# A change to a kernel

A Trainium2 kernel in raw Bass. Each change is traced through the code before it is run; then its result is given, and at the end why.

## The inputs

The reference program's inputs, by name, type and shape:

~~~text
x: float32 [6250, 256]
src: int32 [100000]
dst: int32 [100000]
L0_gnn_W: float32 [256, 256]
L0_gnn_a_l: float32 [1, 4, 64]
L0_gnn_a_r: float32 [1, 4, 64]
L0_ffn_W_gat: float32 [256, 16]
L0_ffn_att_src: float32 [4, 4]
L0_ffn_att_dst: float32 [4, 4]
L0_ffn_b_gat: float32 [16]
L0_ffn_ln_gamma: float32 [16]
L0_ffn_ln_beta: float32 [16]
L0_ffn_W1: float32 [4, 256, 512]
L0_ffn_b1: float32 [4, 512]
L0_ffn_W2: float32 [4, 512, 256]
L0_ffn_b2: float32 [4, 256]
L0_ffn_edge_index: int32 [2, 131072]
~~~

## The kernel

This version passes the check below. Parts that the changes do not touch are left out, as marked.

~~~python
import numpy as np
from contextlib import ExitStack
import concourse.bass as bass
from concourse import mybir
from concourse.alu_op_type import AluOpType as ALU
F32 = mybir.dt.float32
F16 = mybir.dt.float16
BF16 = mybir.dt.bfloat16
I32 = mybir.dt.int32
F32R = mybir.dt.float32r
ACT = mybir.ActivationFunctionType
AX_X = mybir.AxisListType.X
P = 128
LANE_BITS = 7
# ... lines 15 to 36 left out
    def wait(self, value=None):
        self.eng.wait_ge(self.sem, self.base + self.n if value is None else value)
    def enter(self, r, per_round):
        self.before, self.per_round = self.base + self.n, per_round
# ... lines 41 to 54 left out
SLOT_BITS = 17
SLOTS = 1 << (SLOT_BITS - LANE_BITS)
# ... lines 57 to 65 left out
def runs_of(bits, *layouts):
    out = []
    for b in sorted(bits, key=layouts[0].get, reverse=True):
        steps = [lay[b] for lay in layouts]
# ... lines 70 to 74 left out
def pairs(buf, offset, dims):
# ... lines 76 to 94 left out
class Sort:
    def __init__(self, nc, sems, q, ctx, tag, edges, key_dram, val_dram, n_nodes, c, psum):
        def sb(name, s, dt=F32):
            return ctx.enter_context(nc.sbuf_tensor(f"{tag}_{name}", s, dt))
        def sem(name):
            return sems.new(f"{tag}_{name}")
        self.rows = max(p for p in range(1, P + 1) if edges % p == 0 and edges // p <= SLOTS)
# ... lines 102 to 105 left out
        self.buf = [sb("code", [P, SLOTS]), sb("spare", [P, SLOTS])]
# ... lines 107 to 109 left out
        self.s_over, self.s_back, self.s_turned, self.s_half = sem("over"), sem("back"), sem("turned"), sem("half")
# ... lines 111 to 114 left out
    def codes(self, v):
# ... lines 116 to 132 left out
    def short_levels(self, v, levels, after=None):
# ... lines 134 to 147 left out
    def high_stages(self, v, k):
        n = k - SHORT - 1
        d, cur = k if k < SLOT_BITS else None, None
        for a in range(k - 1, LANE_BITS - 1, -1):
            to = (a + LANE_BITS + 1) % 2
            dst = topped(TURNED, k) if a > LANE_BITS else layout(*cut_bits(k), *kept_bits(k))
            if cur is None:
# ... lines 155 to 157 left out
                v.wait_ge(self.s_turned, 4 * n + 2)
# ... lines 159 to 166 left out
    def low_stages(self, v, k):
        n = k - SHORT - 1
        d, lay, top = k if k < SLOT_BITS else None, layout(*range(LANE_BITS), *cut_bits(k)), cut_bits(k)[-1]
        for value in range(2):
            one, _, low, high = exchange_views(self.psum, lay, self.buf[0], lay, LANE_BITS - 1, d, (top, value))
            v.wait_ge(self.s_turned, 4 * n + 3 + value)
# ... lines 173 to 179 left out
    def copy_over(self, a, n):
        a.wait_ge(self.s_turned, n * 4 + 1)
        a.activation(self.half[:, :], self.psum[:, SLOTS // 2:SLOTS], ACT.Copy).then_inc(self.s_half, 1)
    def copy_back(self, a, n):
        for value in range(2):
            a.wait_ge(self.s_turned, n * 4 + (3 + value))
            bank = self.psum[:, value * SLOTS // 2:(value + 1) * SLOTS // 2].rearrange("p (c b i) -> p c b i", b=2, i=P // 2)
            a.activation(self.half[:, value * SLOTS // 4:(value + 1) * SLOTS // 4].rearrange("p (c i) -> p c i", i=P // 2),
                         bank[:, :, 1, :], ACT.Copy).then_inc(self.s_half, 1)
    def turn_over(self, pe, n):
        pe.wait_ge(self.s_over, n + 1)
        for at in range(8):
            e = (at + 4) % 8
            last = pe.transpose(self.psum[:, e * P:(e + 1) * P], self.buf[0][:, e * P:(e + 1) * P], self.c["ident"][:, :])
            if at % 4 == 3:
                last.then_inc(self.s_turned, 1)
    def turn_back(self, pe, n):
        pe.wait_ge(self.s_back, n + 1)
        for e in range(8):
            last = pe.transpose(self.psum[:, e * P:(e + 1) * P], pairs(self.buf[1], e, [(8, P)]), self.c["ident"][:, :])
            if e % 4 == 3:
                last.then_inc(self.s_turned, 1)
# ... lines 202 to 205 left out
    def tensor(self, pe, first):
        with pe.Fori(first, LONG) as n:
            self.turn_over(pe, n)
            self.turn_back(pe, n)
class RunIndex:
    def __init__(self, nc, ctx, tag, J, n_tiles):
        def sb(name, s, dt=F32):
            return ctx.enter_context(nc.sbuf_tensor(f"{tag}_{name}", s, dt))
        T = n_tiles
        self.J, self.T = J, T
        self.col, self.newrun = sb("col", [P, J], I32), sb("newrun", [P, J], BF16)
# ... lines 217 to 220 left out
class RankTiles:
    def __init__(self, nc, ctx, n_tiles, psum):
        def sb(name, s, dt=F32):
            return ctx.enter_context(nc.sbuf_tensor(f"rank_{name}", s, dt))
# ... lines 225 to 230 left out
        self.n, self.many = sb("n", [P, T, 2]), sb("many", [P, T])
        self.first, self.last = sb("first", [P, T + 1]), sb("last", [P, T])
# ... lines 233 to 341 left out
class Runs:
    def __init__(self, sems, q, tag, index, order, tiles, c, iota):
        assert index.J == SLOTS and order.rows == P and order.cols == SLOTS
        self.index, self.J, self.q, self.c, self.code = index, index.J, q, c, order.out
# ... lines 346 to 352 left out
    def load_prior(self, a):
        a.wait_ge(self.s_sorted, self.sorted)
        for lo, hi in EVENLY:
            a.dma_start(self.prior[lo + 1:hi + 1, :].bitcast(F32), self.code[lo:hi, :]).then_inc(self.s_prior, 16)
        a.wait_ge(self.s_blank_next, 1)
        a.dma_start(self.next[0:P - 1, :], self.code[1:P, 0:1]).then_inc(self.s_prior, 16)
    def read(self, v):
        J, c, x = self.J, self.c, self.index
        code = self.code[:, :].bitcast(I32)
# ... lines 362 to 412 left out
class Spread:
    def __init__(self, nc, sems, q, ctx, tag, runs, own, own_table, width):
        def sb(name, s, dt=F32):
            return ctx.enter_context(nc.sbuf_tensor(f"{tag}_{name}", s, dt))
        def sem(name):
            return sems.new(f"{tag}_{name}")
        J = runs.J
# ... lines 420 to 459 left out
class Attend:
    RING = 3
    def __init__(self, nc, top, q, ctx, tag, runs, own_edge, carry, table, D, unit, picked):
        def sb(name, s, dt=F32):
            return ctx.enter_context(nc.sbuf_tensor(f"{tag}_{name}", s, dt))
        def sem(name):
            return top.new(f"{tag}_{name}")
        J, U, W = runs.J, unit, D + 2 * HEADS
        assert J % U == 0
        self.runs, self.own_edge, self.table, self.D, self.U, self.W, self.J = runs, own_edge, table, D, U, W, J
        self.units, self.F, self.picked = J // U, D // HEADS, picked
        self.sums = nc.dram_tensor(f"{tag}_sums", [P * J + 1, W], F32, kind="Internal").ap()
        self.nothing, self.s_nothing, self.s_blank = sb("nothing", [1, W]), sem("nothing"), sem("nothing_made")
# ... lines 473 to 480 left out
    def gpsimd(self, g):
        U, TW = self.U, self.D + HEADS
# ... lines 483 to 490 left out
    def sync(self, sp):
        U, rows = self.U, P * self.J
# ... lines 493 to 495 left out
        for u in range(self.units):
            z = u % self.RING
            sp.wait_ge(self.s_scanned, u + 1)
            sp.dma_start(sums[:, u * U:(u + 1) * U, :], self.ring[z][:, :, :]).then_inc(self.s_stored[z], 16)
        for z in range(self.RING):
            sp.wait_ge(self.s_stored[z], 16 * len(range(z, self.units, self.RING)))
        sp.wait_ge(self.s_nothing, 16)
    def begin_vector(self, v):
        U, q = self.U, self.q
# ... lines 505 to 510 left out
    def scores(self, v, u):
        U, D, F, W, runs, q = self.U, self.D, self.F, self.W, self.runs, self.q
        rows, z = self.ring[u % self.RING], u % self.RING
        high, prior = self.high[u % 2], self.high[1 - u % 2]
        new = runs.newrun[:, u * U:(u + 1) * U]
        v.wait_ge(self.s_rows[z], 16 * sum(U - self.picked[i] for i in range(z, u + 1, self.RING)))
# ... lines 517 to 523 left out
        for h in range(HEADS):
            q.step(v.tensor_tensor_scan(high[:, h, 1:U + 1], new, self.score[:, h, :], prior[:, h, U:U + 1],
                                        ALU.add, ALU.max))
        q.wait()
        q.step(v.tensor_tensor(self.drop[:, 1, :, :], high[:, :, 0:U],
                               new.unsqueeze(1).to_broadcast([P, HEADS, U]), ALU.add))
        q.step(v.tensor_tensor(self.drop[:, 0, :, :], self.score[:, :, :], high[:, :, 1:U + 1], ALU.subtract))
        q.wait()
        q.step(v.tensor_tensor(self.drop[:, 1, :, :], self.drop[:, 1, :, :], high[:, :, 1:U + 1], ALU.subtract))
        q.wait()
        v.sem_inc(self.s_drop, 1)
        q.step(v.tensor_copy(rows[:, :, D + HEADS:W], high[:, :, 1:U + 1].rearrange("p h u -> p u h")))
# ... lines 536 to 538 left out
    def weigh_first(self, v, u):
        U, D, F, q = self.U, self.D, self.F, self.q
        rows = self.ring[u % self.RING]
# ... lines 542 to 545 left out
        for a in range(0, U, step):
            b = min(a + step, U)
# ... lines 548 to 557 left out
        rows, decay = self.ring[u % self.RING], self.factor[:, 1, :, :]
# ... lines 559 to 561 left out
    def weigh_second(self, v, u):
        q, rows = self.q, self.ring[u % self.RING]
        q.eng = v
        self.scan(v, u, self.D // 4, self.D)
        q.wait()
        v.tensor_copy(self.carry[:, :], rows[:, self.U - 1, :]).then_inc(self.s_scanned, 1)
        v.wait_ge(self.s_scanned, u + 1)
    def exponents(self, a, u):
        a.wait_ge(self.s_drop, u + 1)
        a.activation(self.factor[:, :, :, :], self.drop[:, :, :, :], ACT.Exp).then_inc(self.s_exp, 1)
# ... lines 572 to 578 stand in the diff
        def sem(name):
            return ctx.enter_context(nc.semaphore(f"pick_{name}"))
# ... lines 581 to 590 stand in the diff
        self.ps_rows = [ctx.enter_context(nc.psum_tensor(f"pick_rows{i}", [P, 512], F32)) for i in range(self.BANKS)]
        self.s_att, self.s_code, self.s_turned, self.s_codes = sem("att"), sem("code"), sem("turned"), sem("codes")
        self.s_node, self.s_hot = sem("node"), sem("hot")
        self.s_kept, self.s_done = sem("kept"), sem("done")
    def place(self, nc, ctx, temps):
        def sb(name, s, dt=F32):
            return ctx.enter_context(nc.sbuf_tensor(f"pick_{name}", s, dt))
        n, S, D = self.n, self.SPAN, self.D
        self.table = sb("table", [P, 2, self.G, S * D], F32R)
        self.hot = [sb(f"hot{z}", [P, self.G, self.COLS * P], F32R) for z in range(2)]
        self.prod, self.tile = sb("prod", [P, 2, D, S]), sb("tile", [P, n])
        self.code, self.whole, self.node, self.group = [temps[:, i * n:(i + 1) * n] for i in range(4)]
    def load(self, sp):
        sp.dma_start(self.att[:, :], self.att_dram.partition_broadcast(P)).then_inc(self.s_att, 16)
    def codes_vector(self, v):
        q, n, U, D, S, G = self.q, self.n, self.U, self.D, self.SPAN, self.G
        q.eng = v
        def do(ins):
            q.step(ins)
            q.wait()
        col = self.runs.col[:, :].rearrange("p (u k) -> p u k", k=U)
        whole, node = self.whole.bitcast(I32), self.node.bitcast(I32)
# ... lines 613 to 622 stand in the diff
        q.step(v.tensor_copy(self.code, node))
        q.wait()
        do(v.tensor_scalar(self.group, self.tile[:, :], float(S), None, ALU.is_ge))
        for g in range(2, G):
            do(v.scalar_tensor_tensor(out=self.group, in0=self.tile[:, :], scalar=float(g * S), in1=self.group,
# ... lines 628 to 630 left out
        q.step(v.scalar_tensor_tensor(out=self.code, in0=self.group, scalar=float(P), in1=self.code,
                                      op0=ALU.mult, op1=ALU.add))
        q.step(v.memset(self.codes, 0.0))
        q.step(v.tensor_copy(self.first[:, :], self.c["ident"][:, 0:self.ROUND]))
# ... lines 635 to 638 left out
    def table_vector(self, v, spare):
        q, T, D, S, G = self.q, self.T, self.D, self.SPAN, self.G
# ... lines 641 to 645 left out
        rest = spare[:, 0:size].rearrange("p (g d s) -> p g d s", g=G, s=S)
        whole, high = spare[:, 0:size], spare[:, size:2 * size]
        q.step(v.memset(rest[:, G - 1, :, :], 0.0))
        q.wait()
        for g in range(G):
            lo, hi = g * S, min((g + 1) * S, T)
            q.step(v.tensor_copy(rest[:, g, :, 0:hi - lo], self.rows[:, lo:hi, 0:D].rearrange("p t d -> p d t")))
# ... lines 653 to 655 left out
        q.step(v.tensor_tensor(self.table[:, 1, :, :].rearrange("p g n -> p (g n)"), whole, high, ALU.subtract))
        q.wait()
        v.sem_inc(self.s_kept, self.BANKS)
        v.wait_ge(self.s_att, 16)
        v.wait_ge(self.s_node, 1)
# ... lines 661 to 681 stand in the diff
            last = pe.matmul(self.ps_node[:, k * P:(k + 1) * P], self.first[:, row:row + 1].to_broadcast([P, P]),
                             self.codes[:, bass.ds(at, P)], start=True, stop=True)
        return last
    def tensor(self, pe, r, slot):
        G, per = self.G, self.ROUND // self.COLS
        i, half = divmod(slot, 2)
        if half == 0:
            pe.wait_ge(self.s_hot, r * (per * G) + (i + 1) * G)
            self.nodes(pe, r * P + (i + 1) // per * P, (i + 1) % per)
        for k in range(2):
            pe.wait_ge(self.s_kept, r * self.ROUND + (slot * 2 + k + 1))
            last = self.column(pe, self.ps_rows[k], i % 2, half * 2 + k)
        return last
    def column(self, pe, bank, z, k):
        S, G, D = self.SPAN, self.G, self.D
# ... lines 697 to 705 left out
    def slots(self, s):
        first = s + s // 4
        return range(first, first + 1 + (s % 4 == 3))
    def take(self, v, slot):
        S, D = self.SPAN, self.D
        tiles = self.c["iota16"][:, 0:S].unsqueeze(1).to_broadcast([P, D, S])
        for k in range(2):
            n = slot * 2 + k
            v.scalar_tensor_tensor(out=self.prod[:, k, :, :], in0=tiles, scalar=self.tile[:, n:n + 1],
                                   in1=self.ps_rows[k][:, 0:S * D].rearrange("p (d s) -> p d s", d=D),
                                   op0=ALU.is_equal, op1=ALU.mult).then_inc(self.s_kept, 1)
    def put(self, v, att, slot):
        q, D = self.q, self.D
        q.eng = v
        chunk, half = divmod(slot, 2)
        u, first, many, i = self.chunk[chunk]
        rows = att.ring[u % att.RING]
        if half == 0 and chunk + 1 < self.chunks:
            self.hots(v, chunk + 1)
        at = first + i * self.COLS + 2 * half
        if i == 0 and half == 0 and u >= att.RING:
            v.wait_ge(att.s_stored[u % att.RING], 16 * (u // att.RING))
        v.wait_ge(self.s_kept, self.BANKS + slot * 2 + 2)
        q.step(v.tensor_reduce(rows[:, at:at + 2, 0:D], self.prod[:, :, :, :], AX_X, ALU.add))
        q.wait()
        if half and (i + 1) * self.COLS == many:
            space = self.prod[:, :, :, :].rearrange("p k d s -> p (k d s)")[:, 0:many * D]
            q.step(v.tensor_tensor(space.rearrange("p (n d) -> p n d", d=D), rows[:, first:first + many, 0:D],
                                   self.att[:, :].unsqueeze(1).to_broadcast([P, many, D]), ALU.mult))
            q.wait()
            q.step(v.tensor_reduce(rows[:, first:first + many, D:D + HEADS],
                                   space.rearrange("p (n h f) -> p n h f", n=many, h=HEADS), AX_X, ALU.add))
            q.wait()
    def end_vector(self, v):
        v.sem_inc(self.s_done, 1)
class Collect:
    SPACE = (3 + 4 * HEADS) * P
    def __init__(self, nc, top, q, ctx, tag, runs, att, acc, c, space, psum=None, stored=(), patches=None, mended=None):
        def sb(name, s, dt=F32):
            return ctx.enter_context(nc.sbuf_tensor(f"{tag}_{name}", s, dt))
        def sem(name):
            return top.new(f"{tag}_{name}")
        def ps(name):
            return ctx.enter_context(nc.psum_tensor(f"{tag}_{name}", [P, 512], F32))
        self.runs, self.att, self.acc, self.c, self.stored = runs, att, acc, c, stored
        self.patches, self.mended = patches, mended
        W = att.W
# ... lines 753 to 762 left out
        self.s_share, self.s_linked, self.s_turn, self.s_turned = sem("share"), sem("linked"), sem("turn"), sem("turned")
        self.s_sum, self.s_tail, self.s_two, self.s_scale = sem("sum"), sem("tail"), sem("two"), sem("scale")
        self.s_fixed, self.s_put, self.s_blank = sem("fixed"), sem("put"), sem("blank")
# ... lines 766 to 768 left out
        runs, att = self.runs, self.att
# ... lines 770 to 792 left out
        att, runs, c, D, q = self.att, self.runs, self.c, self.att.D, self.q
# ... lines 794 to 805 left out
        att, runs, c, D, F, W = self.att, self.runs, self.c, self.att.D, self.att.F, self.att.W
# ... lines 807 to 853 left out
    def scalar(self, a):
# ... lines 855 to 857 left out
        a.activation(self.shareT[:, :, :], self.ps_turn[:, 0:HEADS * P].rearrange("p (h q) -> p h q", h=HEADS), ACT.Copy)\
            .then_inc(self.s_turned, 1)
        a.wait_ge(self.s_two, 1)
        a.activation(self.scale[:, :, :], self.two[:, :, :], ACT.Exp).then_inc(self.s_scale, 1)
    def tensor(self, pe):
        att, c, D, F = self.att, self.c, self.att.D, self.att.F
        pe.wait_ge(self.s_spread, 1)
        for h in range(HEADS):
            pe.matmul(self.ps_high[:, h * P:(h + 1) * P], c["ones"][:, :], self.spread[:, h, :], start=True, stop=True)
        pe.matmul(self.ps_row[:, 0:P], c["ones"][:, :], self.spread[:, HEADS, :], start=True, stop=True)\
            .then_inc(self.s_seen, 1)
        pe.wait_ge(self.s_linked, 1)
        for h in range(HEADS):
            last = pe.transpose(self.ps_turn[:, h * P:(h + 1) * P], self.share[:, h, :], c["ident"][:, :])
        last.then_inc(self.s_turn, 1)
        pe.wait_ge(self.s_turned, 1)
        for h in range(HEADS):
            pe.matmul(self.ps_sum[:, h * F:(h + 1) * F], self.shareT[:, h, :], att.carry[:, h * F:(h + 1) * F],
                      start=True, stop=True)
            last = pe.matmul(self.ps_sum[:, D + h:D + h + 1], self.shareT[:, h, :], att.carry[:, D + h:D + h + 1],
                             start=True, stop=True)
        last.then_inc(self.s_sum, 1)
class Join(Collect):
    def __init__(self, nc, top, q, ctx, tag, runs, att, acc, c, space, hot):
        super().__init__(nc, top, q, ctx, tag, runs, att, acc, c, space)
        T, D = runs.T, att.D
        def sb(name, s):
            return ctx.enter_context(nc.sbuf_tensor(f"{tag}_{name}", s, F32))
# ... lines 886 to 889 left out
        self.pairs = [(i, min(i + 2, BATCH)) for i in range(0, BATCH, 2)]
# ... lines 891 to 910 left out
    def divided(self, v):
        D, F = self.att.D, self.att.F
# ... lines 913 to 922 left out
        (lo, hi), D = self.pairs[b], self.att.D
# ... lines 924 to 926 left out
        (lo, hi), D = self.pairs[b], self.att.D
# ... lines 928 to 931 left out
class Normalise:
    def tiles(self, nc, ctx, sems, tag, q, c, x_dram, w_dram, own_dram, far_dram, n_tiles):
        def sb(name, s, dt=F32):
            return ctx.enter_context(nc.sbuf_tensor(f"{tag}_{name}", s, dt))
        def sem(name):
            return sems.new(f"{tag}_{name}")
        T, D, DIM = n_tiles, w_dram.shape[1], x_dram.shape[1]
        K = DIM // P
# ... lines 940 to 1025 left out
class First(Normalise):
    AFTER_STAGE = {6: 0, 17: 1, 27: 2, 38: 3}
    AHEAD, BESIDE = 28, ((1, 4), (2, 4), (3, 4), (3, 2))
    def __init__(self, nc, sems, q, ctx, c, x_dram, w_dram, own_dram, far_dram, own, table, own_table):
        sb, sem = self.tiles(nc, ctx, sems, "np1", q, c, x_dram, w_dram, own_dram, far_dram, own.shape[1])
        def ps(name):
            return ctx.enter_context(nc.psum_tensor(f"np1_{name}", [P, 512], F32))
        self.own, self.table, self.own_table = own, table, own_table
        self.xnT, self.rows = sb("xnT", [P, 2, self.K, P]), sb("rows", [P, 2, BATCH, self.D + 2 * HEADS])
# ... lines 1035 to 1067 left out
    def figures(self, a, g, i):
# ... lines 1069 to 1071 left out
        for n in (2 * i, 2 * i + 1):
            t, done = g * BATCH + n % BATCH, g * 2 * BATCH + n
            if n == BATCH:
                a.wait_ge(self.s_sum, done)
                a.activation(self.negative[:, at], self.total[:, at], ACT.Copy, scale=-1.0 / self.DIM).then_inc(self.s_negative, 1)
# ... lines 1077 to 1094 left out
    def step_scalar(self, a, t):
# ... lines 1096 to 1100 left out
        if 1 <= t <= self.T:
# ... lines 1102 to 1104 left out
            a.activation(self.xnT[:, (t - 1) % 2, :, :],
                         self.psT[(t - 1) % 2][:, 0:K * P].rearrange("p (k n) -> p k n", k=K), ACT.Copy).then_inc(self.s_xnT, 1)
# ... lines 1107 to 1125 left out
    def project_tensor(self, pe, t):
        W = self.D + 2 * HEADS
# ... lines 1128 to 1134 left out
    def steps(self, level):
# ... lines 1136 to 1138 left out
class Middle(Normalise):
    EARLY = 4
    def __init__(self, nc, sems, q, ctx, c, col, x_dram, x_mid, w_dram, own_dram, far_dram, xnT, rows, table, own_table):
        sb, sem = self.tiles(nc, ctx, sems, "mid", q, c, x_dram, w_dram, own_dram, far_dram, col.runs.T)
        def ps(name):
            return ctx.enter_context(nc.psum_tensor(f"mid_{name}", [P, 512], F32))
        self.col, self.acc, self.x_mid = col, col.acc, x_mid
        self.xnT, self.rows, self.table, self.own_table = xnT, rows, table, own_table
# ... lines 1147 to 1149 left out
    def store(self, sp, ffn):
        TW = self.D + HEADS
# ... lines 1152 to 1170 left out
    def vector(self, v):
        q, D1, F = self.q, self.col.att.D, self.col.att.F
        q.eng = v
        for g in range(self.batches):
# ... lines 1175 to 1188 left out
            for i, (lo, hi) in enumerate(self.col.pairs):
                v.wait_ge(self.col.s_base, g * len(self.col.pairs) + i + 1)
# ... lines 1191 to 1195 left out
    def scalar(self, a):
        K, TW = self.K, self.D + HEADS
        def keep(t):
            a.wait_ge(self.s_pt, t + 1)
            a.activation(self.xnT[:, :, t * P:(t + 1) * P], self.psT[t % 2][:, 0:K * P].rearrange("p (k n) -> p k n", k=K),
                         ACT.Copy).then_inc(self.s_xnT, 1)
# ... lines 1202 to 1217 left out
    def tensor(self, pe):
        K, W, col = self.K, self.D + 2 * HEADS, self.col
        self.wait_x(pe, 0)
        for b in range(len(col.banks) - 1):
            col.base(pe, 0, b, self.x)
        pe.wait_ge(col.s_hot, 1)
        pe.wait_ge(col.s_even, 1)
        for b in range(len(col.banks)):
            if b == len(col.banks) - 1:
                col.base(pe, 0, b, self.x)
            col.fixed(pe, 0, b)
        pe.wait_ge(self.s_wcat, 1)
        def bases(g, some):
            if g < self.batches:
                if some[0] == 0:
                    self.wait_x(pe, g)
                    pe.wait_ge(col.s_hot, g + 1)
                    pe.wait_ge(self.s_added, g)
                for b in some:
                    col.base(pe, g, b, self.x)
                    col.fixed(pe, g, b)
        def project(t):
            g, i = t // BATCH, t % BATCH
            pe.wait_ge(self.s_xnT, t + 1)
            if i == 0 and g >= 2:
                pe.wait_ge(self.s_rows, g - 1)
            for k in range(K):
                last = pe.matmul(self.psH[g % 2][:, i * W:(i + 1) * W], self.xnT[:, k, t * P:(t + 1) * P], self.w[:, k, :],
                                 start=(k == 0), stop=(k == K - 1))
            if i == BATCH - 1:
                last.then_inc(self.s_ph, 1)
        for t in range(self.T):
            g, i = divmod(t, BATCH)
            if i == 0:
                bases(g + 1, range(0, 2))
            self.turn(pe, t)
            if i in (0, 2):
                bases(g + 1, range(2 + i // 2, 3 + i // 2))
            if t % BATCH:
                project(t - 1)
            if t % BATCH == BATCH - 1:
                project(t)
class Experts:
    BT, LAG = 7, 5
    HALVES = ((0, 4), (4, 7))
    PAIRS = ((0, 2), (2, 4), (4, 6), (6, 7))
    def __init__(self, nc, ctx, xnT, w1_dram, b1_dram, w2_dram, b2_dram, n_tiles):
        E, DIM, HID = w1_dram.shape
        self.E, self.DIM, self.HID, self.K, self.FT = E, DIM, HID, DIM // P, HID // P
        self.xnT, self.w1_dram, self.b1_dram, self.w2_dram, self.b2_dram = xnT, w1_dram, b1_dram, w2_dram, b2_dram
        self.rounds = n_tiles // self.BT
        assert n_tiles % self.BT == 0 and E % 2 == 0
        def sb(name, s, dt=F32):
            return ctx.enter_context(nc.sbuf_tensor(f"ffn_{name}", s, dt))
        def sem(name):
            return ctx.enter_context(nc.semaphore(f"ffn_{name}"))
        self.b1 = sb("b1", [P, E * self.FT])
        self.b2 = sb("b2", [P, E, DIM])
        self.products = nc.dram_tensor("products", [self.rounds, P, E, self.BT, DIM], F32, kind="Internal").ap()
        self.psH = [ctx.enter_context(nc.psum_tensor(f"ffn_psH{i}", [P, 512], F32)) for i in range(2)]
        self.psY = [ctx.enter_context(nc.psum_tensor(f"ffn_psY{i}", [P, 512], F32)) for i in range(2)]
        self.STEPS = E * self.FT
        self.steps = self.rounds * self.STEPS
        assert self.FT == len(self.PAIRS)
        self.s_w, self.s_step, self.s_hidden, self.s_hid, self.s_prod = sem("w"), sem("step"), sem("hidden"), sem("hid_made"), sem("prod")
# ... lines 1283 to 1291 left out
    def load_first(self, sp):
        E, K = self.E, self.K
# ... lines 1294 to 1298 left out
    def load_second(self, sp):
        E = self.E
# ... lines 1301 to 1304 left out
    def hidden(self, pe, r, s):
        FT, K, BT, HID, half = self.FT, self.K, self.BT, self.HID, self.BT * P // 2
        e, f = divmod(s, FT)
        for part in range(2):
            pe.wait_ge(self.s_hid, r * (2 * self.STEPS) + (2 * s + part + 1))
# ... lines 1310 to 1314 left out
    def product(self, pe, r, n):
        FT, DIM = self.FT, self.DIM
        e, j = divmod(n % self.STEPS, FT)
        lo, hi = self.PAIRS[j]
        pe.wait_ge(self.s_prod, r * self.STEPS + (n + 1))
        for t in range(lo, hi):
            for f in range(FT):
                last = pe.matmul(self.psY[j % 2][:, (t - lo) * DIM:(t - lo + 1) * DIM],
                                 self.hid[:, e % 2, f, t * P:(t + 1) * P], self.w2[:, e * FT + f, :],
                                 start=(f == 0), stop=(f == FT - 1))
        return last
    def tensor(self, pe, pick):
        def picks(r, slot):
            pick.tensor(pe, r, slot).then_inc(self.s_step, 1)
        pe.wait_ge(self.s_w, 16 * (self.K + 1))
        for s in range(self.STEPS):
            slots = pick.slots(s)
            if s == self.LAG:
                pe.wait_ge(self.s_w2, 16)
            if s >= self.LAG:
                self.product(pe, 0, s - self.LAG)
            for slot in slots[:-1]:
                picks(0, slot)
            self.hidden(pe, 0, s).then_inc(self.s_hidden, 1)
            picks(0, slots[-1])
        with pe.Fori(1, self.rounds) as r:
            for s in range(self.STEPS):
                slots = pick.slots(s)
                self.product(pe, r, s - self.LAG)
                picks(r, slots[0])
                self.hidden(pe, r, s).then_inc(self.s_hidden, 1)
                for slot in slots[1:]:
                    picks(r, slot)
# ... lines 1348 to 1354 stand in the diff
            a.sem_inc(s_kept, 16)
        a.wait_ge(self.s_w, 16 * (self.K + 1))
        for r in range(self.rounds):
            for s in range(self.STEPS):
                self.activate(a, r, s)
                if r or s > self.LAG:
                    self.store(a, r, s - self.LAG - 1)
                beside(r * self.STEPS + s)
    def activate(self, a, r, s):
        half = self.BT * P // 2
        e, f = divmod(s, self.FT)
        a.wait_ge(self.s_hidden, r * self.STEPS + (s + 1))
# ... lines 1367 to 1369 left out
    def store(self, a, r, n):
        e, j = divmod(n % self.STEPS, self.FT)
        if j % 2:
            (lo, hi), s_kept = self.HALVES[j // 2], self.s_kept[j // 2]
            a.wait_ge(self.s_prod, r * self.STEPS + (n + 3))
            a.dma_start(self.products[bass.ds(r + n // self.STEPS, 1), :, e, lo:hi, :].rearrange("o p t d -> (o p) t d"),
                        self.prod[:, lo:hi, :]).then_inc(s_kept, 16)
    def all_kept(self, eng):
        for s_kept in self.s_kept:
            eng.wait_ge(s_kept, 16 * self.E * self.rounds + 16)
# ... lines 1380 to 1382 left out
    def add(self, v, n):
        e, j = n // self.FT, n % self.FT
        lo, hi = self.PAIRS[j]
        if j % 2 == 0:
            v.wait_ge(self.s_kept[j // 2], 16 * e + 16)
        v.tensor_tensor(self.prod[:, lo:hi, :], self.psY[j % 2][:, 0:(hi - lo) * self.DIM].rearrange("p (t d) -> p t d", d=self.DIM),
                        self.b2[:, e % self.E, :].unsqueeze(1).to_broadcast([P, hi - lo, self.DIM]), ALU.add)\
            .then_inc(self.s_prod, 1)
    def collect_psum(self):
        return [ps[:, :] for ps in self.psH + self.psY]
    def freed_by_scalar(self, pe):
        pe.wait_ge(self.s_hid, 2 * self.rounds * self.E * self.FT + 2)
class Mix:
    R = 3
    BY_PE, ORDER = (0, 1, 2, 4), (0, 1, 3, 2, 5, 4, 6)
    PAIRS = tuple((a, min(a + 2, BATCH)) for a in range(0, BATCH, 2))
    HALVES = ((0, 4), (4, BATCH))
    def __init__(self, nc, ctx, gates, ffn, x, space, x_dram, out_dram, ident, banks, diagonals):
        rounds, _, E, B, DIM = ffn.products.shape
        assert B == BATCH
        self.T, self.E, self.DIM, self.N = rounds * B, E, DIM, out_dram.shape[0]
        self.gate, self.products, self.x_dram, self.out_dram, self.x = gates.gate, ffn.products, x_dram, out_dram, x
        self.ident, self.banks = ident, banks
        def sem(name):
            return ctx.enter_context(nc.semaphore(f"mix_{name}"))
# ... lines 1408 to 1422 left out
        z, (lo, hi) = i % self.R, self.HALVES[half]
# ... lines 1424 to 1455 left out
    def tensor(self, pe):
        E, DIM = self.E, self.DIM
        for n, i in enumerate(self.BY_PE):
            z = i % self.R
            if n >= 2:
                pe.wait_ge(self.s_v, self.done[self.BY_PE[n - 2]])
            for j, (lo, hi) in enumerate(self.PAIRS):
                if j % 2 == 0:
                    self.brought(pe, i, j // 2)
                for k in range(lo, hi):
                    m = n * BATCH + k
                    pe.wait_ge(self.s_diagonal, (m + 1) * E)
                    for e in range(E):
                        last = pe.matmul(self.bank(n, j)[:, (k - lo) * DIM:(k - lo + 1) * DIM],
                                         self.diagonal[m % len(self.diagonal)][:, e, :], self.ring[z][:, k, e, :],
                                         start=(e == 0), stop=(e == E - 1))
                    last.then_inc(self.s_tile, 1)
    def add(self, v, i):
        n = self.BY_PE.index(i)
        v.wait_ge(self.s_in, 16)
        for j, (lo, hi) in enumerate(self.PAIRS):
            v.wait_ge(self.s_tile, n * BATCH + hi)
            x = self.x[:, i * BATCH + lo:i * BATCH + hi, :]
            v.tensor_tensor(x, self.bank(n, j)[:, 0:(hi - lo) * self.DIM].rearrange("p (t d) -> p t d", d=self.DIM), x, ALU.add)\
                .then_inc(self.s_v, 1)
# ... lines 1481 to 1483 left out
        lo, hi = i * B, min((i + 1) * B, full)
# ... lines 1485 to 1495 left out
        for half, (lo, hi) in enumerate(self.HALVES):
# ... lines 1497 to 1518 left out
LIVE = P - 1
SHORT_ROUNDS, TURNING = 1, 4
GROUPS = 3
WIDE = 33
CHAINS = GROUPS * WIDE
UNIT_STEPS = 30
class ChainIndex:
    def __init__(self, nc, ctx, tag, edges, n_tiles, kept):
        def sb(name, s, dt=F32):
            return ctx.enter_context(nc.sbuf_tensor(f"{tag}_{name}", s, dt))
        self.steps = -(-edges // (LIVE * CHAINS))
        self.M, self.T, self.chunks = self.steps * LIVE, n_tiles, self.steps * CHAINS
        self.slots = self.M * CHAINS
        self.rows = P * self.chunks
        M, T = self.M, n_tiles
        self.col, self.end_lane = sb("col", [P, self.chunks + CHAINS], I32), sb("end_lane", [P, self.chunks], F16)
# ... lines 1535 to 1537 left out
class ChainRuns:
    SPLIT = (0, 96), (96, CHAINS)
    def __init__(self, nc, sems, q, ctx, tag, index, edges, flat, tiles, att, own, own_table, starts, c):
# ... lines 1541 to 1544 left out
        self.index, self.q, self.c, self.flat, self.att = index, q, c, flat, att
# ... lines 1546 to 1548 left out
        slot, spare = att.ring[2][:, :, :].rearrange("p u w -> p (u w)"), att.hot[:, :, :, :].rearrange("p b u l -> p (b u l)")
        self.code, self.colf, self.place, self.rowf, self.run_end = [slot[0:CHAINS, i * M:(i + 1) * M] for i in range(5)]
# ... lines 1551 to 1558 left out
        self.div = [ctx.enter_context(nc.sbuf_tensor(f"{tag}_div{i}", [P, x.T], F32)) for i in range(4)]
        self.div_i = ctx.enter_context(nc.sbuf_tensor(f"{tag}_div_i", [P, x.T], I32))
        self.units = nc.dram_tensor(f"{tag}_own_units", [K, GROUPS, WIDE, LIVE * HEADS], F32, kind="Internal").ap()
# ... lines 1562 to 1566 left out
        self.s_seed, self.s_filled, self.s_units = sem("seed"), sem("filled"), sem("units")
        self.s_following = sem("following")
        self.s_new, self.s_runs = sem("new_made"), sem("runs_by_group")
    def load(self, sp):
        x = self.index
        chains = self.flat[0:x.slots].rearrange("(p m) -> p m", p=CHAINS)
        for lo, hi in self.SPLIT:
            sp.dma_start(self.code[lo:hi, :], chains[lo:hi, :]).then_inc(self.s_code, 16)
        codes = self.flat[0:P * self.J].bitcast(I32).rearrange("(p j) -> p j", p=P)
        sp.dma_start(self.even, codes).then_inc(self.s_even, 16)
        for lo, hi in EVENLY:
            sp.dma_start(self.prior[lo + 1:hi + 1, :], codes[lo:hi, :]).then_inc(self.s_even, 16)
# ... lines 1579 to 1588 left out
        for lo, hi in self.SPLIT:
# ... lines 1590 to 1614 left out
    def vector(self, v):
        x, q, c, ranks = self.index, self.q, self.c, self.ranks
        M, K = x.M, x.steps
# ... lines 1618 to 1632 left out
        code = self.code.bitcast(I32)
# ... lines 1634 to 1687 left out
        whole, rest, quotient, step = [t[0:CHAINS, 0:1] for t in self.div]
# ... lines 1689 to 1728 left out
    def tensor(self, pe):
        ranks = self.ranks
        pe.wait_ge(self.s_colf, 1)
        self.turn_index(pe, 0, self.colf.rearrange("p (k l) -> p k l", k=self.index.steps))
        ranks.begin_rows(pe)
        batches = self.index.T // BATCH
        for t in range(self.index.T):
            ranks.rows(pe, 0, 0, t)
            b, k = divmod(t, BATCH)
            if t == 0:
                ranks.count_past(pe)
            elif b and k == 1:
                ranks.nexts(pe, b - 1, (b - 1) * BATCH, b * BATCH)
        ranks.nexts(pe, batches - 1, (batches - 1) * BATCH, self.index.T)
        pe.wait_ge(self.s_ends, 1)
        self.turn_index(pe, 1, self.end)
class ChainAttend:
    SUB, NSUB = 11, 3
    EARLY, LATE = range(0, 2), range(2, 3)
    def __init__(self, nc, top, q, ctx, tag, index, carry, table, D, c):
        def sb(name, s, dt=F32):
            return ctx.enter_context(nc.sbuf_tensor(f"{tag}_{name}", s, dt))
# ... lines 1751 to 1757 left out
        self.nothing, self.s_nothing, self.s_blank = sb("nothing", [1, W]), sem("nothing"), sem("nothing_made")
# ... lines 1759 to 1764 left out
        self.drop, self.both = sb("drop", [WIDE, HEADS, P]), sb("both", [WIDE, 2 * HEADS, P])
# ... lines 1766 to 1772 left out
        self.pairs = [(a, min(a + 2, self.SUB)) for a in range(0, self.SUB, 2)]
# ... lines 1774 to 1852 left out
    def begin_tensor(self, pe):
        pe.sem_inc(self.s_sum, self.NSUB * len(self.pairs))
    def bring_scores(self, pe, n, z):
        rows, D, ident = self.ring[z], self.D, self.c["ident"]
# ... lines 1857 to 1870 left out
        rows, TW, NP = self.ring[z], self.TW, len(self.pairs)
# ... lines 1872 to 1881 left out
    def begin_scalar(self, a):
        a.sem_inc(self.s_out, 2)
        a.activation(self.iota, self.c["iota16"][:, :], ACT.Copy).then_inc(self.s_iota, 1)
    def weigh(self, a, n, z):
        TW, W = self.TW, self.W
        a.wait_ge(self.s_drop, n(GROUPS, z + 1))
        a.activation(self.both[:, 0:HEADS, :], self.drop[:, :, :], ACT.Exp).then_inc(self.s_exp, 1)
        a.wait_ge(self.s_back, n(GROUPS, z + 1))
        a.activation(self.ring[z][:, :, TW:W], self.highest, ACT.Copy).then_inc(self.s_out, 1)
    def take_sums(self, a, n, z):
        rows, TW, NP = self.ring[z], self.TW, len(self.pairs)
        per = self.NSUB * NP
        for b in range(self.NSUB):
            for i, (lo, hi) in enumerate(self.pairs):
                at = (z * self.NSUB + b) * NP + i
                a.wait_ge(self.s_sum, n(GROUPS * per, at + 1 + per))
                a.activation(rows[:, b * self.SUB + lo:b * self.SUB + hi, 0:TW], self.psS[at % 2][:, 0:hi - lo, 0:TW],
                             ACT.Copy).then_inc(self.s_out, 1)
# ... lines 1900 to 1926 left out
        rows = self.ring[z]
# ... lines 1928 to 1961 left out
        rows = self.ring[z]
# ... lines 1963 to 1977 left out
def make_constants(nc, ctx):
    def sb(name, s, dt=F32):
        return ctx.enter_context(nc.sbuf_tensor(f"const_{name}", s, dt))
    c = {"iota16": sb("iota16", [P, P], F16), "each16": sb("each16", [P, P, 8], F16), "part_id": sb("part_id", [P, 1]), "ones": sb("ones", [P, P]),
         "before": sb("before", [P, P]), "after": sb("after", [P, P]), "ident": sb("ident", [P, P])}
# ... lines 1983 to 2000 left out
class Gates:
    def __init__(self, nc, ctx, acc, self_rows, own, col, bias_dram, gamma_dram, beta_dram, E, parts, space):
        T, W = acc.shape[1], HEADS * E
        def sb(name, s, dt=F32):
            return ctx.enter_context(nc.sbuf_tensor(f"gate_{name}", s, dt))
        def sem(name):
            return ctx.enter_context(nc.semaphore(f"gate_{name}"))
# ... lines 2008 to 2021 left out
        self.earlier = sb("earlier", [P, E, E])
# ... lines 2023 to 2133 left out
def gnn_moe_kernel(nc, x_dram, src, dst, W, a_l, a_r, W_gat, att_src, att_dst, b_gat, ln_gamma, ln_beta, W1, b1, W2,
                   b2, edge_index, out_dram):
    N, DIM = x_dram.shape
# ... lines 2137 to 2145 left out
    with ExitStack() as ctx:
        def sb(name, s, dt=F32, where=ctx):
            return where.enter_context(nc.sbuf_tensor(name, s, dt))
# ... lines 2149 to 2161 left out
        flat = nc.dram_tensor("e1_flat", [P * SLOTS], F32, kind="Internal").ap()
# ... lines 2163 to 2230 left out
        with ExitStack() as stage:
# ... lines 2232 to 2234 left out
            rest = chains.steps - SHORT_ROUNDS - TURNING
# ... lines 2236 to 2239 left out
            with nc.Block() as block:
# ... lines 2241 to 2322 left out
                def _(v):
# ... lines 2324 to 2353 left out
                    with v.Fori(0, rest) as r:
# ... lines 2355 to 2364 left out
                        q.leave(rest)
# ... lines 2366 to 2369 left out
        with ExitStack() as second:
# ... lines 2371 to 2374 left out
            with ExitStack() as stage:
# ... lines 2376 to 2382 left out
                ffn = Experts(nc, stage, xnT, W1, b1, W2, b2, T)
                pick = Pick(nc, stage, q, runs, rows2, att_src,
                            own[:, :, :].rearrange("p t h -> p (t h)"), c["each16"][:, :, :].rearrange("p a b -> p (a b)"),
                            c, D2, UNIT2)
                att = Attend(nc, sems, q, stage, "at2", runs, own_edge, carry, table2, D2, UNIT2, pick.counts)
                col = Collect(nc, sems, q, stage, "co2", runs, att, acc2, c,
                              spread.seed[:, :, :].rearrange("p j h -> p (j h)"), ffn.collect_psum(),
                              [(att.s_stored[z], 16 * len(range(z, att.units, att.RING))) for z in range(att.RING)] +
# ... lines 2391 to 2393 left out
                              ln_beta, W1.shape[0], (range(0, 3), range(3, 7)), spread.seed[:, :, :].rearrange("p j h -> p (j h)"))
                with ExitStack() as brief:
                    ffn.place(nc, brief)
                    pick.place(nc, brief, ffn.hid_space)
                space = sb("late_space", [P, Mix.R * BATCH * W1.shape[0] * DIM], where=stage)
                mix = Mix(nc, stage, gates, ffn, xnT[:, :, :].rearrange("p k n -> p (k n)").rearrange("p (t d) -> p t d", d=DIM),
# ... lines 2400 to 2406 stand in the diff
                    at += at % 4 == 3
                    placed[u] = (at,) + ((at + 1, at + 2), (at + 1, at + 3), (at + 2, at + 3))[at % 4]
                scored, begun, ended = [{steps[n]: u for u, steps in placed.items()} for n in range(3)]
                with nc.Block() as block:
                    @block.sync
                    def _(sp):
                        mid.load(sp)
                        pick.load(sp)
                        spread.clear_starts(sp)
                        mid.store(sp, ffn)
# ... lines 2417 to 2419 left out
                        mix.begin(sp, ffn, pick.s_done)
# ... lines 2421 to 2444 left out
                    def _(v):
# ... lines 2446 to 2453 left out
                        pick.codes_vector(v)
# ... lines 2455 to 2457 left out
                        pick.table_vector(v, ffn.prod_space)
                        ffn.begin_vector(v)
                        def picked(slot):
                            v.wait_ge(ffn.s_step, slot + 1)
                            pick.take(v, slot)
                        for i in range(ffn.steps):
                            r, s = divmod(i, ffn.STEPS)
                            first, *more = [r * pick.SLOTS + slot for slot in pick.slots(s)]
                            picked(first)
                            if i >= ffn.LAG:
                                ffn.add(v, i - ffn.LAG)
                            pick.put(v, att, first)
# ... lines 2470 to 2472 left out
                                att.scores(v, scored[i])
                            if i in begun:
                                att.weigh_first(v, begun[i])
                            if i in ended:
                                att.weigh_second(v, ended[i])
# ... lines 2478 to 2486 stand in the diff
                        att.weigh(v, last)
                        col.begin_vector(v)
                        col.vector(v)
                        gates.vector(v, 0)
                        v.sem_inc(mix.s_gates, 1)
# ... lines 2492 to 2499 left out
                    def _(a):
# ... lines 2501 to 2505 left out
                        pick.begin_scalar(a)
                        a.wait_ge(mid.s_early, 16 * mid.EARLY)
                        ffn.scalar(a, beside)
                        for i in range(ffn.steps, ffn.steps + ffn.LAG + 1):
                            ffn.store(a, 0, i - ffn.LAG - 1)
                        att.exponents(a, att.units - 1)
# ... lines 2512 to 2527 left out
                            mix.store(a, i)
                        mix.end(a)
                    @block.tensor
                    def _(pe):
                        join.tensor(pe)
# ... lines 2533 to 2540 stand in the diff
    import concourse.bacc as _bacc
    from concourse.bass_utils import run_bass_kernel_spmd as _run
    nc = _bacc.Bacc("TRN2", target_bir_lowering=False, num_devices=1)
    names = ["x", "src", "dst", "L0_gnn_W", "L0_gnn_a_l", "L0_gnn_a_r", "L0_ffn_W_gat", "L0_ffn_att_src",
             "L0_ffn_att_dst", "L0_ffn_b_gat", "L0_ffn_ln_gamma", "L0_ffn_ln_beta", "L0_ffn_W1", "L0_ffn_b1",
# ... lines 2546 to 2557 left out
~~~

## The check

Each version is built for the chip and then run in the instruction-level simulator with its race detector on. The run must end, and the outputs must be finite and agree with the reference within bounds. A version can fail by a data race, a semaphore race, a deadlock, NaN or inf, wrong values, a read of memory that it has not written, or a refusal by the build. The simulator fills memory that was never written with NaN and refuses most reads of bytes that still belong to an earlier tile. The race detector takes semaphore waits and drains, with what follows from them, as order. Queue order serves between TensorE's matmuls and transposes, except in the row-tile case below; on another engine it does not order a compute instruction's write after an earlier compute instruction's read, whatever the distance. It also counts as data races, when nothing orders them, two engines on one PSUM bank and 32-partition quadrant, reads included; two matmuls from different row tiles of one tiling mode into one bank and quadrant; and two Pool instructions in which different Q7 cores both read or both write the same 16 partitions, the cores being counted from each operand's start partition. A wait on an engine's compute instruction covers its earlier compute instructions. Most reads of SBUF or PSUM bytes last written under another tensor's name are refused, padding included.

## Change 1, to the kernel above

~~~diff
--- before.py
+++ after.py
@@ -572,7 +572,7 @@
 class Pick:
     COLS, SPAN, BANKS, ROUND = 4, 25, 2, 40
     SLOTS = ROUND // 2
-    FEW, MANY, PAIRS = 16, 20, 6
+    FEW, MANY, PAIRS, LATE = 16, 20, 6, 12
     def __init__(self, nc, ctx, q, runs, rows, att_dram, kept, codes, c, D, unit):
         def sb(name, s, dt=F32):
             return ctx.enter_context(nc.sbuf_tensor(f"pick_{name}", s, dt))
@@ -581,10 +581,11 @@
         self.units, self.U, self.D, self.T = runs.J // unit, unit, D, runs.T
         self.q, self.runs, self.rows, self.att_dram, self.c = q, runs, rows, att_dram, c
         self.counts = [self.MANY if u % 2 and u < 2 * self.PAIRS else self.FEW for u in range(self.units)]
+        self.counts[-1] += self.LATE
         self.chunk = [(u, unit - many, many, i) for u, many in enumerate(self.counts) for i in range(many // self.COLS)]
         self.n, self.chunks = sum(self.counts), len(self.chunk)
         self.G, S = -(-self.T // self.SPAN), self.SPAN
-        assert self.n == self.chunks * self.COLS and self.n % self.ROUND == 0 and self.n // self.ROUND < 8
+        assert self.n == self.chunks * self.COLS and self.n % self.ROUND == self.LATE and self.n // self.ROUND == 7
         self.lane, self.att, self.first = kept[:, 0:self.G], kept[:, self.G:self.G + D], sb("first", [P, self.ROUND], F16)
         self.codes = codes
         self.ps_node = ctx.enter_context(nc.psum_tensor("pick_node", [P, 512], F32))
@@ -613,10 +614,12 @@
         both, pairs = self.FEW + self.MANY, self.PAIRS
         for to, shift, mask in ((whole, LANE_BITS, (1 << (COL_BITS - LANE_BITS)) - 1), (node, 0, P - 1)):
             paired = to[:, 0:pairs * both].rearrange("p (u k) -> p u k", k=both)
-            rest = to[:, pairs * both:n].rearrange("p (u k) -> p u k", k=self.FEW)
+            last = n - self.counts[-1]
+            rest = to[:, pairs * both:last].rearrange("p (u k) -> p u k", k=self.FEW)
             for out, code in ((paired[:, :, 0:self.FEW], col[:, 0:2 * pairs:2, U - self.FEW:U]),
                               (paired[:, :, self.FEW:both], col[:, 1:2 * pairs:2, U - self.MANY:U]),
-                              (rest, col[:, 2 * pairs:self.units, U - self.FEW:U])):
+                              (rest, col[:, 2 * pairs:self.units - 1, U - self.FEW:U]),
+                              (to[:, last:n], col[:, self.units - 1, U - self.counts[-1]:U])):
                 q.step(v.tensor_scalar(out, code, shift, mask, ALU.logical_shift_right, ALU.bitwise_and))
         q.wait()
         q.step(v.tensor_copy(self.tile[:, :], whole))
@@ -661,21 +664,21 @@
         self.hots(v, 0)
     def begin_tensor(self, pe, s_rows, batches):
         pe.wait_ge(self.s_code, 1)
-        for i in range(self.n // self.ROUND):
+        for i in range(8):
             if i == 4:
                 pe.wait_ge(s_rows, batches)
-            lo, hi = i * self.ROUND, (i + 1) * self.ROUND
-            last = pe.transpose(self.ps_rows[i // 4][0:self.ROUND, i % 4 * P:(i % 4 + 1) * P], self.code[:, lo:hi],
+            lo, hi = i * self.ROUND, min((i + 1) * self.ROUND, self.n)
+            last = pe.transpose(self.ps_rows[i // 4][0:hi - lo, i % 4 * P:(i % 4 + 1) * P], self.code[:, lo:hi],
                                 self.c["ident"][:, :])
-            if i in (3, self.n // self.ROUND - 1):
+            if i % 4 == 3 or i == 6:
                 last.then_inc(self.s_turned, 1)
-        pe.wait_ge(self.s_codes, 2)
+        pe.wait_ge(self.s_codes, 3)
         self.nodes(pe, 0, 0).then_inc(self.s_node, 1)
     def begin_scalar(self, a):
-        for i, many in enumerate((4, self.n // self.ROUND - 4)):
+        for i, (lo, hi, rows) in enumerate(((0, 4, self.ROUND), (4, 7, self.ROUND), (7, 8, self.LATE))):
             a.wait_ge(self.s_turned, i + 1)
-            a.activation(self.codes[0:self.ROUND, i * 512:i * 512 + many * P], self.ps_rows[i][0:self.ROUND, 0:many * P], ACT.Copy)\
-                .then_inc(self.s_codes, 1)
+            a.activation(self.codes[0:rows, lo * P:hi * P], self.ps_rows[lo // 4][0:rows, lo % 4 * P:(lo % 4 + hi - lo) * P],
+                         ACT.Copy).then_inc(self.s_codes, 1)
     def nodes(self, pe, at, i):
         for k in range(self.COLS):
             row = i * self.COLS + k
@@ -1348,7 +1351,7 @@
     def end_tensor(self, pe, s):
         if s == self.LAG - 4:
             self.freed_by_scalar(pe)
-        self.product(pe, self.rounds, s - self.LAG).then_inc(self.s_step, 1)
+        self.product(pe, self.rounds, s - self.LAG)
     def scalar(self, a, beside):
         a.sem_inc(self.s_hid, 2)
         for s_kept in self.s_kept:
@@ -2400,7 +2403,7 @@
                           space, x1, out_dram, c["ident"],
                           pick.ps_rows + [pick.ps_node, att.factor[:, :, :, :].rearrange("p a h u -> p (a h u)")] + ffn.psH + ffn.psY,
                           [ring[:, :, :].rearrange("p u w -> p (u w)") for ring in att.ring])
-                assert pick.n == pick.ROUND * ffn.rounds and pick.slots(ffn.STEPS - 1)[-1] == pick.SLOTS - 1
+                assert pick.LATE == 2 * (ffn.LAG + 1) and pick.slots(ffn.STEPS - 1)[-1] == pick.SLOTS - 1
                 placed = {}
                 for u in range(att.units - 1):
                     at = FIRST_UNIT + u * (ffn.steps - FIRST_UNIT - 4) // (att.units - 2)
@@ -2478,9 +2481,12 @@
                             for slot in more:
                                 picked(slot)
                                 pick.put(v, att, slot)
-                        for i in range(ffn.LAG):
-                            v.wait_ge(ffn.s_step, ffn.rounds * pick.SLOTS + i + 1)
-                            ffn.add(v, ffn.steps + i - ffn.LAG)
+                        for i in range(ffn.LAG + 1):
+                            slot = ffn.rounds * pick.SLOTS + i
+                            picked(slot)
+                            if i < ffn.LAG:
+                                ffn.add(v, ffn.steps + i - ffn.LAG)
+                            pick.put(v, att, slot)
                         last = att.units - 1
                         pick.end_vector(v)
                         att.scores(v, last)
@@ -2533,8 +2539,10 @@
                         mid.tensor(pe)
                         pick.begin_tensor(pe, mid.s_rows, mid.batches)
                         ffn.tensor(pe, pick)
-                        for s in range(ffn.LAG):
-                            ffn.end_tensor(pe, s)
+                        for s in range(ffn.LAG + 1):
+                            if s < ffn.LAG:
+                                ffn.end_tensor(pe, s)
+                            pick.tensor(pe, ffn.rounds, s).then_inc(ffn.s_step, 1)
                         col.tensor(pe)
                         mix.tensor(pe)
 def kernel(**inputs):
~~~

### Trace

1. The hunks, in order.
- `LATE = 12` joins the `Pick` constants.
- `counts[-1] += LATE`: `n` becomes 7·40 + 12 = 292, `chunks` 73. This sizes `tile`, `code`, `whole`, `node`, `group`.
- `codes_vector`: the last unit gets its own `tensor_scalar`, into `to[:, last:n]`.
- `begin_tensor`: eight transposes into `ps_rows[0]` and `ps_rows[1]`, `s_turned` raised at i = 3, 6, 7, the wait on `s_codes` becomes 3. `begin_scalar`: three copies into `codes`.
- `end_tensor` no longer raises `s_step`.
- The assert now ties `LATE` to `2 * (LAG + 1)`.
- VectorE tail: six `picked` and `put` calls around five `ffn.add` calls.
- TensorE tail: six `pick.tensor(pe, ffn.rounds, s)` calls, each raising `s_step`.

2. Counts. The old asserts gave `n % 40 == 0` and `n == ROUND * rounds`. The new assert requires `n // 40 == 7`, so the old n is 280 and rounds is 7. 6·36 = 216, and the remaining 64 is four units of 16, so `units` is 16. The last unit holds 28, and `last` = 264. `rest` is `to[:, 216:264]`, three units of 16, matching `col[:, 12:15, ...]`. The last piece is 264:292, 28 wide, against `col[:, 15, U-28:U]`. With U = 1024/16 = 64 that slice is legal. `LATE == 2 * (5 + 1)` holds. The four temps need 4·292 = 1168 columns of `ffn.hid_space`, whose size is in lines left out.

3. The transposes. Each `ps_rows[i]` is `[P, 512]` fp32, 2 KiB per partition, exactly one bank.
- i = 0..3: `ps_rows[0][0:40, 0:512]`; `s_turned` becomes 1 at i = 3.
- i = 4: waits `s_rows >= batches`, then `ps_rows[1][0:40, 0:128]`.
- i = 5, 6: `ps_rows[1][0:40, 128:384]`; `s_turned` becomes 2 at i = 6.
- i = 7: lo = 280, hi = 292, output `ps_rows[1][0:12, 384:512]`; `s_turned` becomes 3.

The operand `code[:, 280:292]` is fp32 SBUF, written by `tensor_copy(self.code, node)` over all n columns, with `s_code` waited at the top. The output is PSUM and 12 partitions match 12 input columns, so it is a legal transpose.

4. The copies on ScalarE.
- i = 0: waits `s_turned >= 1`, reads `ps_rows[0][0:40, 0:512]`, writes `codes[0:40, 0:512]`.
- i = 1: waits `s_turned >= 2`, reads `ps_rows[1][0:40, 0:384]`, writes `codes[0:40, 512:896]`.
- i = 2: waits `s_turned >= 3`, reads `ps_rows[1][0:12, 384:512]`, writes `codes[0:12, 896:1024]`. `each16` is `[P, P, 8]`, 1024 columns, so this ends exactly at the edge.

Every byte read is written before its wait is met.

5. Does anything keep transpose 7 apart from copy 1? Copy 1 reads bank `ps_rows[1]`, partitions 0 to 39, which is quadrants 0 and 1. Transpose 7 writes the same bank, partitions 0 to 11, quadrant 0. Copy 1 is released by `a.wait_ge(self.s_turned, 2)`, met when transpose 6 completes. That wait covers transpose 6 and earlier ones, not transpose 7. In the other direction, TensorE has no wait between transposes 6 and 7: the only wait in the loop is `if i == 4: pe.wait_ge(s_rows, batches)`, and `pe.wait_ge(self.s_codes, 3)` stands after the loop. So neither access is ordered before the other.

The columns are disjoint, 0:384 against 384:512. The Trainium skill, in "PSUM — Partial Sum Buffer", states that two engines on one bank and quadrant collide even at different addresses, and that the guard must go by bank and quadrant rather than by address. The check counts this pair as a data race. The old code raised the second increment on the last transpose into that bank, so the copy followed all writes to it; the new eighth transpose falls behind that increment. The pair is unordered on every schedule.

6. Copy 0 against transposes 4 to 7: `ps_rows[0]` and `ps_rows[1]` are separate banks, no conflict. Copy 2 waits for value 3, after which TensorE is held by `s_codes >= 3`. `s_turned` and `s_codes` each have one incrementing engine, so no wait can be met by a different increment.

7. `s_step` in the tail. The rounds raise it 7·20 = 140 times. The tail raises it to 141..146, and `picked(slot)` for slots 140..145 waits 141..146. For s < 5, `product` is issued before `pick.tensor`. Matmuls complete in program order on TensorE, so `picked(140 + i)` also covers the product that `ffn.add(v, steps + i - 5)` reads. The removed increment and removed wait are replaced one for one.

8. `s_kept` and `s_prod` in the tail. `pick.tensor(pe, 7, s)` waits `280 + 2s + k + 1`. The count starts at `BANKS` = 2 and each `take` adds 2, so after slot 139 it is 282. s = 0 needs 281 and 282. s = 5 needs 291 and 292, reached after `take(144)`: 2 + 2·145 = 292. `product(pe, 7, s - 5)` waits `s_prod >= 7·16 + s - 4`, supplied by adds two products back; those adds depend only on earlier picks. `freed_by_scalar` at s = 1 waits on ScalarE's last activations, which need only `s_hidden`. No cycle appears in these lines.

9. `nodes` in the tail. Slot 138 already called `nodes(pe, 6P + P, 0)`, column 896, rows 0..3, formerly on memset zeros and now on real codes, after `s_codes >= 3`. Tail s = 0, 2, 4 call `nodes` at column 896 with i + 1 = 1, 2, 3: rows 4..7, 8..11, 12..15. Rows 12..15 hold the zeros of `memset(self.codes, 0.0)`, so they are written. The waits on `s_hot` are (70 + i + 1)·G, up to 73·G. `hots` runs for chunks 0..72, 73 calls; its body is in lines left out. `put(144)` has chunk 72 and skips `hots(73)` through `chunk + 1 < self.chunks`.

10. `put` for unit 15: `first` = 36, chunks 66..72, i = 0..6, last `at` = 36 + 24 + 2 = 62, rows 62:64, inside U. The closing step fires at (6 + 1)·4 == 28 and takes `many * D` = 28·D of `prod`, which holds 50·D. `att.scores(v, last)` follows the last `put`. `s_rows` uses `U - picked[i]` from the same `counts`; the gather lines are left out.

11. `col.tensor` reuses `psH` and `psY`; the adds that read `psY` still precede `col.begin_vector` on VectorE, whose waits are left out.

12. Weighing. The counts, shapes and tail waits close in steps 2, 4, 7, 8 and 10. The one fault shown by printed lines is step 5: the TensorE write to `ps_rows[1][0:12, 384:512]` and the ScalarE read of `ps_rows[1][0:40, 0:384]`, one bank and quadrant 0, with no semaphore between them. It arises before the expert rounds begin, ahead of anything in the tail, and holds on every schedule. The forecast is a data race reported as a PSUM bank conflict.

Verdict before the run: it fails with a data race (chance of passing: 4 in 100).

### Result

The version failed with a data race.

~~~text
PsumBankConflict: PSUM bank conflict (core 0): Activation READ(pick_rows1) and the earlier PE WRITE(pick_rows1) both use PSUM bank 6, partitions 0-31, and nothing orders them: the earlier instruction is PE instruction #2352 and engine Activation is only synchronized with PE instructions through #2351.
Prior Instruction I-15179 :  PE Matmult out=[dt.float32@pick_rows1_set+384:[[512, 12], [1, 128]]] in=[dt.float32@const_ident_set:[[128, 128], [1, 128]], dt.float32@ffn_space_set+280:[[17152, 128], [1, 12]]] start_tensor_calc=True stop_tensor_calc=True is_transpose=True tile_size=(128, 32) tile_position=(0, 0)  update:S[pick_turned]++1
Current Instruction I-14042 : ACT Activation wait:S[pick_turned]>=2 out=[dt.float16@const_each16_set+512:[[1024, 40], [1, 384]]] in=[dt.float32@pick_rows1_set:[[512, 40], [1, 384]], 0, 1, 0] func=ActivationFunctionType.Copy  update:S[pick_codes]++1
~~~

## Trying a fix

Step 5 found this. PE #2352 is transpose 7, writing `pick_rows1` from column 384, 12 partitions; the Activation reading 40 partitions by 384 columns waits `pick_turned` >= 2, which covers #2351, transpose 6. Both use bank 6, partitions 0-31. The copies of this bank must wait for its last transpose.

~~~diff
--- before.py
+++ after.py
@@ -671,5 +671,5 @@
             last = pe.transpose(self.ps_rows[i // 4][0:hi - lo, i % 4 * P:(i % 4 + 1) * P], self.code[:, lo:hi],
                                 self.c["ident"][:, :])
-            if i % 4 == 3 or i == 6:
+            if i % 4 == 3:
                 last.then_inc(self.s_turned, 1)
         pe.wait_ge(self.s_codes, 3)
@@ -677,5 +677,5 @@
     def begin_scalar(self, a):
         for i, (lo, hi, rows) in enumerate(((0, 4, self.ROUND), (4, 7, self.ROUND), (7, 8, self.LATE))):
-            a.wait_ge(self.s_turned, i + 1)
+            a.wait_ge(self.s_turned, lo // 4 + 1)
             a.activation(self.codes[0:rows, lo * P:hi * P], self.ps_rows[lo // 4][0:rows, lo % 4 * P:(lo % 4 + hi - lo) * P],
                          ACT.Copy).then_inc(self.s_codes, 1)
~~~

`s_turned` now rises once per bank, at transposes 3 and 7. The three copies wait for 1, 2 and 2, so both reads of `ps_rows[1]` follow all its writes. They still raise `s_codes` to 3, which TensorE awaits before reusing either bank. No wait asks for a third increment of `s_turned` in the printed lines. The remaining risk is the tail, which the first fault hid: the bodies of `hots` and the gather are left out. The printed counts close, so a pass is likely. Chance of passing: 80 in 100.

The patched version passed the check.

The passing run confirms that waits of 1, 2 and 2 remove the bank conflict, and that the tail it hid runs clean in the simulator; it settles nothing about the chip. The patch cures the fault and keeps the eighth transpose and the late picks. "must wait for its last transpose" is too strong: holding transpose 7 until copy 1 is done would also order the pair.

## Why change 1 failed

Two engines may not use one PSUM bank and quadrant at once, whatever the addresses: the check's statement and the Trainium skill, "PSUM — Partial Sum Buffer", say so. That page reports `PSUM_COLLISION`, status 1004 and wrong reads when they overlap, so a chip is exposed too whenever the timing overlaps (not run). In the original kernel the second increment sat on the last transpose into `ps_rows[1]`, which protected the copy.

The trace in hindsight. Step 5 decided it. Step 8 was wrong to say that ScalarE's last activations need only `s_hidden`: in `Experts.scalar` they also stand behind the `s_prod` waits of earlier `store` calls, though the passing run bears out its finding of no cycle. Step 8 was also wrong that the adds depend only on earlier picks: where `j % 2 == 0`, `Experts.add` also waits on `s_kept`, which rises when the stores that ScalarE issues complete. In the tail that concerns adds 108 and 110. Step 2 took U = 64 by inference from the asserts; the constant is left out. Steps 9, 10 and 11 rested partly on left-out lines (`hots`, the gather, the waits of `col.begin_vector`). The patched version differs only in `begin_tensor` and `begin_scalar`, so its pass bears out the rest of the change, the room for 1168 temp columns included, in the simulator and not on a chip. The trace named no second fault, and none appeared.

To carry over. When a change adds a TensorE write to a PSUM bank that another engine reads, check that each reader's wait covers the last write into that bank and quadrant, not merely the last write to the columns it reads, or that every later write there waits for the reader.
